# A change to a kernel

A Trainium2 kernel in Tile for eight cores. Each change is traced through the code before it is run; then its result is given, and at the end why.

## The inputs

From the reference program:

~~~python
kernel_name = 'mk_adaln_d1_jaxref_r4_19d30b'
~~~

The reference program's inputs, by name, type and shape, before any split over the cores:

~~~text
L0_attn_x: bfloat16 [1, 4096, 256]
L0_attn_W_attn: bfloat16 [256, 768]
L0_attn_W_proj: bfloat16 [256, 256]
L0_ffn_W: bfloat16 [256, 256]
L0_ffn_b: bfloat16 [256]
L0_ffn_lora_down: bfloat16 [4, 100]
L0_ffn_lora_up: bfloat16 [50, 4]
L0_ffn_down_aux: bfloat16 [100, 256]
L0_ffn_up_aux: bfloat16 [256, 50]
L0_c: bfloat16 [1, 256]
L0_wmod: bfloat16 [256, 1536]
~~~

## The kernel

This version passes the check below. Lines that stand in the diff are not repeated here, as marked.

~~~python
import math
import numpy as np
import concourse.bass as bass
# ... lines 4 to 9 stand in the diff
AF = mybir.ActivationFunctionType
OP = mybir.AluOpType
AX = mybir.AxisListType
GROUPS = [list(range(8))]
T, C, HD = 4096, 256, 16
NB = T // 128
NC = T // 512
SCALE = 0.25
SHIFT_RAW = 48.0 / SCALE
DEN_LIMIT = 1.0e37
def input_shard_spec():
    return {}
def kernel(tc: tile.TileContext, ins: dict, outs: list) -> None:
    nc = tc.nc
    out = outs[0]
    x = ins["L0_attn_x"]
    pid = nc.partition_id()
    import contextlib
    with contextlib.ExitStack() as es:
# ... lines 29 to 41 stand in the diff
        xv = x[0].rearrange("(b p) c -> p b c", p=128)
        wmod = const.tile([128, 2, 1536], BF, name="wmod")
        wmv = ins["L0_wmod"].rearrange("(k p) n -> p k n", p=128)
# ... lines 45 to 74 stand in the diff
                                fill=0.0, base=0, channel_multiplier=1)
        cmask = const.tile([128, 128], BF, name="cmask")
        nc.gpsimd.memset(cmask[:], 1.0)
        nc.gpsimd.affine_select(out=cmask[:], in_=cmask[:], pattern=[[1, 128]], compare_op=OP.is_ge,
                                fill=0.0, base=0, channel_multiplier=-1)
        mneg = const.tile([128, 128], BF, name="mneg")
        nc.gpsimd.memset(mneg[:], 0.0)
        nc.gpsimd.affine_select(out=mneg[:], in_=mneg[:], pattern=[[-1, 128]], compare_op=OP.is_ge,
                                fill=-1.0e30, base=0, channel_multiplier=1)
        onesh = const.tile([128, 2, 32], BF, name="onesh")
        nc.gpsimd.memset(onesh[:], 0.0)
        nc.gpsimd.memset(onesh[:, 0, 0:16], 1.0)
        nc.gpsimd.memset(onesh[:, 1, 16:32], 1.0)
        kbias = const.tile([128, 1], F32, name="kbias")
        krow = const.tile([128, 4], F32, name="krow")
        nc.gpsimd.memset(krow[:], 0.0)
        nc.gpsimd.affine_select(out=krow[:], in_=krow[:], pattern=[[-32, 4]], compare_op=OP.not_equal,
                                fill=1.0, base=-16, channel_multiplier=1)
        nc.vector.reduce_sum(kbias[:], krow[:], axis=AX.X)
        dt_tile = const.tile([128, 640], BF, name="dt")
        mp = [const.tile([128, 4, 128], BF, name=f"mp{i}") for i in range(2)]
        for t in mp:
            nc.gpsimd.memset(t[:], 0.0)
        vp = big.tile([128, NB, 64], BF, name="vp")
        nc.gpsimd.memset(vp[:], 0.0)
        dd = const.tile([128, 640], F32, name="dd")
        nc.gpsimd.iota(dd[:], pattern=[[1, 640]], base=-15, channel_multiplier=-1,
                       allow_small_or_imprecise_dtypes=True)
        u = const.tile([128, 640], F32, name="du")
        nc.vector.tensor_scalar(u[:], dd[:], 1e-9, 496.0, op0=OP.max, op1=OP.min)
        nc.scalar.activation(u[:], u[:], AF.Ln, scale=1.0 / 496.0)
        nc.scalar.activation(u[:], u[:], AF.Exp, scale=1.0 / math.e)
        nc.vector.tensor_scalar(u[:], u[:], -1.0, 1.0, op0=OP.mult, op1=OP.add)
        m1 = const.tile([128, 640], F32, name="dm1")
        nc.vector.tensor_scalar(m1[:], dd[:], 0.0, None, op0=OP.is_le)
        nc.vector.tensor_tensor(u[:], u[:], m1[:], op=OP.max)
        nc.vector.tensor_scalar(m1[:], dd[:], -15.0, None, op0=OP.is_ge)
        nc.vector.tensor_tensor(u[:], u[:], m1[:], op=OP.mult)
        nc.vector.tensor_scalar(m1[:], dd[:], 496.0, None, op0=OP.is_lt)
        nc.vector.tensor_tensor(dt_tile[:], u[:], m1[:], op=OP.mult)
        sg = const.tile([128, 2], F32, name="sg")
        nc.scalar.activation(sg[:], ccol[:], AF.Exp, scale=-1.0)
        nc.vector.tensor_scalar(sg[:], sg[:], 1.0, None, op0=OP.add)
        nc.vector.reciprocal(sg[:], sg[:])
        sl = const.tile([128, 2], F32, name="sl")
        nc.vector.tensor_tensor(sl[:], sg[:], ccol[:], op=OP.mult)
        s3 = const.tile([128, 2, 3], BF, name="s3")
        res = const.tile([128, 2], F32, name="res")
        nc.vector.tensor_copy(s3[:, :, 0], sl[:])
        nc.vector.tensor_tensor(res[:], sl[:], s3[:, :, 0], op=OP.subtract)
        nc.vector.tensor_copy(s3[:, :, 1], res[:])
        nc.vector.tensor_tensor(res[:], res[:], s3[:, :, 1], op=OP.subtract)
        nc.vector.tensor_copy(s3[:, :, 2], res[:])
        modp = prep_tile([128, 8, 3])
        for vi, v in enumerate((0, 1, 3, 4)):
            for cc in range(2):
                for k in range(2):
                    nc.tensor.matmul(modp[:, 2 * vi + cc, :], wmod[:, k, 256 * v + 128 * cc:256 * v + 128 * cc + 128],
                                     s3[:, k, :], start=(k == 0), stop=(k == 1))
        modc = const.tile([128, 4, 2], F32, name="modc")
        nc.vector.reduce_sum(modc[:].rearrange("p a b -> p (a b)"), modp[:], axis=AX.X)
        nc.vector.tensor_scalar(modc[:, 1::2, :], modc[:, 1::2, :], 1.0, None, op0=OP.add)
        sa_, ca_, sb_, cb_ = 0, 1, 2, 3
        wq = const.tile([128, 2, 128], BF, name="wq")
        wk = const.tile([128, 2, 128], BF, name="wk")
        nc.vector.memset(wq[:], 0.0)
        nc.vector.memset(wk[:], 0.0)
        for k in range(2):
            for t, w in ((0, wq), (1, wk)):
                for rep in range(2):
                    nc.vector.tensor_copy(
                        w[:, k, 64 * rep:64 * rep + 64].rearrange("p (h d) -> p h d", h=2)[:, :, 0:16],
                        wl[:, k, t, :].rearrange("p (h d) -> p h d", h=2))
# ... lines 148 to 182 stand in the diff
            mv = work.tile([128, 4, 2], F32, tag="mv", name="mv")
            for a in range(4):
# ... lines 185 to 195 stand in the diff
                    nc.tensor.transpose(tp[:, cc, 128 * a:128 * a + 128], xn[:, a, 128 * cc:128 * cc + 128], ident[:])
            for cc in range(2):
                if c < 2 and cc == 0:
                    nc.scalar.activation(hT[:, cc, 512 * c:512 * c + 512], tp[:, cc, :], AF.Identity,
                                         bias=modc[:, sa_, cc:cc + 1], scale=modc[:, ca_, cc:cc + 1])
# ... lines 201 to 211 stand in the diff
                    nc.tensor.matmul(v_[:, a, :], hT[:, k, 512 * c + 128 * a:512 * c + 128 * a + 128], wl[:, k, 2, :],
# ... lines 213 to 218 stand in the diff
                for a2 in range(4):
                    a = 4 * c + a2
                    kb = max(a - 1, 0)
                    g = 32 * h
                    nc.tensor.matmul(sp[:, a2, :], QT[g:g + 32, 128 * a:128 * a + 128],
                                     KT[g:g + 32, 128 * kb:128 * kb + 128], start=True, stop=(a != 0))
# ... lines 225 to 301 stand in the diff
            for a2 in range(4):
                a = 4 * c + a2
                nk = (a + 1) * 128
                for h in range(2):
                    parts = work.tile([128, 8], F32, tag="parts", name="parts")
                    g = 32 * h
                    nch = (nk + 511) // 512
                    for i in range(nch):
                        w = min(512, nk - 512 * i)
                        sp = prep_tile([128, 512])
                        lastp = i == nch - 1
                        nc.tensor.matmul(sp[:, 0:w], QT[g:g + 32, 128 * a:128 * a + 128],
                                         KT[g:g + 32, 512 * i:512 * i + w], start=True, stop=not lastp)
                        if lastp:
# ... lines 316 to 407 stand in the diff
            h2 = work.tile([128, 2, 128], BF, tag="h2", name="h2")
# ... lines 409 to 422 stand in the diff
~~~

## The check

Each version is built for the chip and then run in the instruction-level simulator with its race detector on. The run must end, and the outputs must be finite and agree with the reference within bounds. A version can fail by a data race, a semaphore race, a deadlock, NaN or inf, wrong values, a read of memory that it has not written, or a refusal by the build. The simulator fills memory that was never written with NaN and refuses most reads of bytes that still belong to an earlier tile. Tile gives a tile its slot at its first write; tiles of one tag take their slots in the order in which the code first writes them, while other ready work may be reordered; a deadlock over slots is found when the kernel is built.

## Change 1, to the kernel above

~~~diff
--- before.py
+++ after.py
@@ -4,6 +4,7 @@
 import concourse.tile as tile
 from concourse import mybir
 from concourse.kernels.custom_comms.mesh import tile_mesh_allgather_device, tile_mesh_alltoall_device
+ENG = mybir.EngineType
 F32 = mybir.dt.float32
 BF = mybir.dt.bfloat16
 I32 = mybir.dt.int32
@@ -29,13 +30,17 @@
         const = es.enter_context(tc.tile_pool(name="const", bufs=1))
         big = es.enter_context(tc.tile_pool(name="big", bufs=1))
         work = es.enter_context(tc.tile_pool(name="work", bufs=2))
-        ppool = es.enter_context(tc.tile_pool(name="ppool", bufs=3))
-        pdpool = es.enter_context(tc.tile_pool(name="pdpool", bufs=2))
-        spool = es.enter_context(tc.tile_pool(name="spsum", bufs=2, space=bass.MemoryType.PSUM))
+        ppool = es.enter_context(tc.tile_pool(name="ppool", bufs=6))
+        pdpool = es.enter_context(tc.tile_pool(name="pdpool", bufs=4))
+        spool = es.enter_context(tc.tile_pool(name="spsum", bufs=3, space=bass.MemoryType.PSUM))
         apool = es.enter_context(tc.tile_pool(name="apsum", bufs=1, space=bass.MemoryType.PSUM))
         prep = es.enter_context(tc.tile_pool(name="prep", bufs=1, space=bass.MemoryType.PSUM))
+        early = [True]
         def prep_tile(shape, dt=F32):
+            if early[0]:
+                return spool.tile(shape, dt, tag="S", name="prep")
             return prep.tile(shape, dt, tag="prep", name="prep")
+        nc.scalar.preload_act_table_set("natural_log_exp_and_others")
         ccol = const.tile([128, 2], BF, name="ccol")
         nc.sync.dma_start(out=ccol[:], in_=ins["L0_c"][0, :].rearrange("(k p) -> p k", p=128))
         xs = big.tile([128, NB, C], BF, name="xs")
@@ -45,30 +50,30 @@
         wl = const.tile([128, 2, 3, 32], BF, name="wl")
         wav = ins["L0_attn_W_attn"].rearrange("(k p) (t r c) -> p k t r c", p=128, t=3, r=8)
         nc.sync.dma_start(out=xs[:, 0:4, :], in_=xv[:, 0:4, :])
-        nc.scalar.dma_start(out=wmod[:, :, 0:512], in_=wmv[:, :, 0:512])
+        nc.sync.dma_start(out=wmod[:, :, 0:512], in_=wmv[:, :, 0:512])
         for k in range(2):
             nc.gpsimd.dma_start(out=wl[:, k], in_=wav[:, k, :, bass.ds(pid, 1), :])
         nc.sync.dma_start(out=xs[:, 4:8, :], in_=xv[:, 4:8, :])
-        nc.scalar.dma_start(out=wmod[:, :, 512:1536], in_=wmv[:, :, 512:1536])
+        nc.sync.dma_start(out=wmod[:, :, 512:1536], in_=wmv[:, :, 512:1536])
         for c in range(2, NC):
             nc.sync.dma_start(out=xs[:, 4 * c:4 * c + 4, :], in_=xv[:, 4 * c:4 * c + 4, :])
         xres = const.tile([128, 4, C], BF, name="xres")
         for p in range(4):
             nc.gpsimd.dma_start(out=xres[:, p, :], in_=x[0][bass.ds(pid * 128 + 1024 * p, 128), :])
         wp = const.tile([32, 8, C], BF, name="wp")
-        nc.scalar.dma_start(out=wp[:], in_=ins["L0_attn_W_proj"].rearrange("(r p) c -> p r c", p=32))
+        nc.sync.dma_start(out=wp[:], in_=ins["L0_attn_W_proj"].rearrange("(r p) c -> p r c", p=32))
         wf = const.tile([128, 2, C], BF, name="wf")
-        nc.scalar.dma_start(out=wf[:], in_=ins["L0_ffn_W"].rearrange("(k p) c -> p k c", p=128))
+        nc.sync.dma_start(out=wf[:], in_=ins["L0_ffn_W"].rearrange("(k p) c -> p k c", p=128))
         ld = const.tile([4, 100], BF, name="ld")
-        nc.scalar.dma_start(out=ld[:], in_=ins["L0_ffn_lora_down"][:, :])
+        nc.sync.dma_start(out=ld[:], in_=ins["L0_ffn_lora_down"][:, :])
         lu = const.tile([50, 4], BF, name="lu")
-        nc.scalar.dma_start(out=lu[:], in_=ins["L0_ffn_lora_up"][:, :])
+        nc.sync.dma_start(out=lu[:], in_=ins["L0_ffn_lora_up"][:, :])
         da = const.tile([100, C], BF, name="da")
-        nc.scalar.dma_start(out=da[:], in_=ins["L0_ffn_down_aux"][:, :])
+        nc.sync.dma_start(out=da[:], in_=ins["L0_ffn_down_aux"][:, :])
         ua = const.tile([128, 2, 50], BF, name="ua")
-        nc.scalar.dma_start(out=ua[:], in_=ins["L0_ffn_up_aux"].rearrange("(k p) c -> p k c", p=128))
+        nc.sync.dma_start(out=ua[:], in_=ins["L0_ffn_up_aux"].rearrange("(k p) c -> p k c", p=128))
         bB = const.tile([128, C], BF, name="bB")
-        nc.scalar.dma_start(out=bB[:], in_=ins["L0_ffn_b"].rearrange("(o c) -> o c", o=1).broadcast_to((128, C)))
+        nc.sync.dma_start(out=bB[:], in_=ins["L0_ffn_b"].rearrange("(o c) -> o c", o=1).broadcast_to((128, C)))
         ident = const.tile([128, 128], BF, name="ident")
         nc.gpsimd.memset(ident[:], 1.0)
         nc.gpsimd.affine_select(out=ident[:], in_=ident[:], pattern=[[-1, 128]], compare_op=OP.is_equal,
@@ -148,35 +153,32 @@
         hT = big.tile([128, 2, T], BF, name="hT")
         KT = big.tile([128, T], BF, name="KT")
         QT = big.tile([128, T], BF, name="QT")
-        Y = big.tile([32, 8, 4, 128], BF, name="Y")
-        dmax = const.tile([32, NC], F32, name="dmax")
-        def rstd_newton(var_ap, n, pool):
-            v = pool.tile([128, n], F32, tag="nv", name="nv")
-            y = pool.tile([128, n], F32, tag="ny", name="ny")
-            t = pool.tile([128, n], F32, tag="nt", name="nt")
-            nc.vector.tensor_scalar(v[:], var_ap, 1e-5, None, op0=OP.add)
-            nc.vector.tensor_scalar(y[:].bitcast(I32), v[:].bitcast(I32), 1, None, op0=OP.logical_shift_right)
-            nc.vector.tensor_scalar(y[:].bitcast(I32), y[:].bitcast(I32), -1.0, float(0x5F3759DF), op0=OP.mult, op1=OP.add)
-            for _ in range(3):
-                nc.vector.tensor_tensor(t[:], y[:], y[:], op=OP.mult)
-                nc.vector.scalar_tensor_tensor(t[:], t[:], -0.5, v[:], op0=OP.mult, op1=OP.mult)
-                nc.vector.scalar_tensor_tensor(y[:], t[:], 1.5, y[:], op0=OP.add, op1=OP.mult)
-            return y
+        dmax = const.tile([128, NC], F32, name="dmax")
+        eps = const.tile([128, 1], F32, name="eps")
+        nc.vector.memset(eps[:], 1e-5)
+        XF = C + 2
+        og = [const.tile([128, XF], BF, name=f"og{i}") for i in range(4)]
+        E = [big.tile([128, 8, XF], BF, name=f"E{i}") for i in range(4)]
+        def rstd_of(var_ap, n):
+            v = work.tile([128, n], F32, tag="nv", name="nv")
+            nc.scalar.activation(v[:], var_ap, AF.Ln, bias=eps[:])
+            nc.scalar.activation(v[:], v[:], AF.Exp, scale=-0.5)
+            return v
         def q_proj(c):
             qp = prep_tile([128, 512])
             for k in range(2):
                 nc.tensor.matmul(qp[:], wq[:, k, :], hT[:, k, 512 * c:512 * c + 512], start=(k == 0), stop=(k == 1))
             nc.vector.tensor_copy(QT[:, 512 * c:512 * c + 512], qp[:])
-        def place_max(c, mx, shift):
-            m = mp[c % 2]
-            ov = m[:].rearrange("p a (r h d) -> p a r h d", r=2, h=2)
+        def put_max(c, mx, shift):
+            ov = mp[c % 2][:].rearrange("p a (r h d) -> p a r h d", r=2, h=2)
             for rep in range(2):
                 nc.vector.tensor_scalar(ov[:, :, rep, :, 16], mx[:], -1.0, -shift, op0=OP.mult, op1=OP.add)
+        def place_max(c):
             qp = prep_tile([128, 512])
             for k in range(2):
                 nc.tensor.matmul(qp[:], wq[:, k, :], hT[:, k, 512 * c:512 * c + 512], start=(k == 0), stop=False)
             for a in range(4):
-                nc.tensor.matmul(qp[:, 128 * a:128 * a + 128], m[:, a, :], ident[:], start=False, stop=(a == 3))
+                nc.tensor.matmul(qp[:, 128 * a:128 * a + 128], mp[c % 2][:, a, :], ident[:], start=False, stop=(a == 3))
             nc.vector.tensor_copy(QT[:, 512 * c:512 * c + 512], qp[:])
         def prep_chunk(c):
             st = work.tile([128, 4, 6], F32, tag="st", name="st")
@@ -185,11 +187,22 @@
                 nc.vector.bn_stats(st[:, a, :], xs[:, 4 * c + a, :])
             for a in range(4):
                 nc.vector.bn_aggr(mv[:, a, :], st[:, a, :])
-            rs = rstd_newton(mv[:, :, 1], 4, work)
+            yield
+            rs = rstd_of(mv[:, :, 1], 4)
             xn = work.tile([128, 4, C], BF, tag="xn", name="xn")
-            for a in range(4):
-                nc.vector.tensor_scalar(xn[:, a, :], xs[:, 4 * c + a, :], mv[:, a, 0:1], rs[:, a:a + 1],
-                                        op0=OP.subtract, op1=OP.mult)
+            if c < 2:
+                for a in range(4):
+                    nc.vector.tensor_scalar(xn[:, a, :], xs[:, 4 * c + a, :], mv[:, a, 0:1], rs[:, a:a + 1],
+                                            op0=OP.subtract, op1=OP.mult)
+            else:
+                nmr = work.tile([128, 4], F32, tag="nmr", name="nmr")
+                nc.vector.scalar_tensor_tensor(nmr[:], mv[:, :, 0], -1.0, rs[:], op0=OP.mult, op1=OP.mult)
+                for a in range(4):
+                    nc.gpsimd.tensor_scalar(xn[:, a, :], xs[:, 4 * c + a, :], rs[:, a:a + 1], nmr[:, a:a + 1],
+                                            op0=OP.mult, op1=OP.add)
+                yield
+                yield
+            yield
             tp = prep_tile([128, 2, 512], BF)
             for cc in range(2):
                 for a in range(4):
@@ -201,11 +214,17 @@
                 else:
                     nc.vector.tensor_scalar(hT[:, cc, 512 * c:512 * c + 512], tp[:, cc, :],
                                             modc[:, ca_, cc:cc + 1], modc[:, sa_, cc:cc + 1], op0=OP.mult, op1=OP.add)
+            yield
             kp = prep_tile([128, 512])
             for k in range(2):
                 nc.tensor.matmul(kp[:], wk[:, k, :], hT[:, k, 512 * c:512 * c + 512], start=(k == 0), stop=(k == 1))
-            nc.vector.tensor_scalar(KT[:, 512 * c:512 * c + 512], kp[:], kbias[:], None, op0=OP.add)
+            if c < 2:
+                nc.scalar.activation(KT[:, 512 * c:512 * c + 512], kp[:], AF.Identity, bias=kbias[:])
+            else:
+                nc.vector.tensor_scalar(KT[:, 512 * c:512 * c + 512], kp[:], kbias[:], None, op0=OP.add)
+            yield
             q_proj(c)
+            yield
             v_ = prep_tile([128, 4, 32])
             for a in range(4):
                 for k in range(2):
@@ -213,6 +232,7 @@
                                      start=(k == 0), stop=(k == 1))
             nc.vector.tensor_copy(vp[:, 4 * c:4 * c + 4, :].rearrange("p a (h d) -> p a h d", h=4)[:, :, 0:4:3, :],
                                   v_[:].rearrange("p a (h d) -> p a h d", h=2))
+            yield
             mx = work.tile([128, 4, 2], F32, tag="mx", name="mx")
             for h in range(2):
                 sp = prep_tile([128, 4, 128])
@@ -225,77 +245,134 @@
                     if a == 0:
                         nc.tensor.matmul(sp[:, a2, :], ident[:], mneg[:], start=False, stop=True)
                 nc.vector.reduce_max(mx[:, :, h], sp[:], axis=AX.X)
-            place_max(c, mx, SHIFT_RAW)
-        def units_of(c):
-            banks = []
+                if h == 0:
+                    yield
+            put_max(c, mx, SHIFT_RAW)
+            yield
+            place_max(c)
+            yield
+        def tiles_of(c):
             d = 4 * c
-            for h in range(2):
-                banks.append([(d, h, 0, 512, 0)])
-            for h in range(2):
-                banks.append([(d + 1, h, 128, 384, 0), (d + 3, h, 384, 128, 384)])
-            for h in range(2):
-                banks.append([(d + 2, h, 256, 256, 0)])
-            for b in range(d - 1, -1, -1):
-                for h in range(2):
-                    banks.append([(b, h, 0, 512, 0)])
-            return banks
-        def attn_chunk(c):
-            banks = units_of(c)
-            acc = apool.tile([64, 512], F32, tag="acc", name="acc")
-            nband = min(4 * c, 4)
-            last_bank = len(banks) - 1
-            n_y = 8 + 2 * nband
-            y_seen = 0
-            den_total = sum(len(bk) for bk in banks)
-            den_seen = 0
-            groups6 = [banks[i:i + 6] for i in range(0, len(banks), 6)]
-            for grp in groups6:
-                P = ppool.tile([128, 6, 512], BF, tag="P", name="P")
-                for half in range(0, len(grp), 3):
-                    tri = grp[half:half + 3]
-                    S = spool.tile([128, 3, 512], F32, tag="S", name="S")
-                    for j, bank in enumerate(tri):
-                        for (b, h, q0, w, col) in bank:
-                            g = 32 * h + 64 * (b % 2)
-                            nc.tensor.matmul(S[:, j, col:col + w], KT[g:g + 32, 128 * b:128 * b + 128],
-                                             QT[g:g + 32, 512 * c + q0:512 * c + 512] if w + q0 == 512 else
-                                             QT[g:g + 32, 512 * c + q0:512 * c + q0 + w],
-                                             start=True, stop=True)
-                    widths = [sum(u[3] for u in bank) for bank in tri]
-                    j = 0
-                    while j < len(tri):
-                        j2 = j
-                        while j2 + 1 < len(tri) and widths[j2 + 1] == widths[j]:
-                            j2 += 1
-                        nc.scalar.activation(P[:, half + j:half + j2 + 1, 0:widths[j]], S[:, j:j2 + 1, 0:widths[j]],
-                                             AF.Exp, scale=SCALE)
-                        j = j2 + 1
-                PD = None
-                for j, bank in enumerate(grp):
-                    for (b, h, q0, w, col) in bank:
-                        diag = b >= 4 * c
-                        if diag:
-                            nc.vector.tensor_tensor(P[:, j, col:col + 128], P[:, j, col:col + 128], cmask[:], op=OP.mult)
-                        nc.tensor.matmul(acc[0:32, q0:q0 + w], onesh[:, h, :], P[:, j, col:col + w],
-                                         start=(den_seen == 0), stop=(den_seen == den_total - 1))
-                        den_seen += 1
-                        off = 512 * c + q0 - 128 * b
-                        wb = min(w, 640 - off)
-                        if wb > 0:
-                            if PD is None:
-                                PD = pdpool.tile([128, 6, 512], BF, tag="PD", name="PD")
-                            nc.vector.tensor_tensor(PD[:, j, col:col + wb], P[:, j, col:col + wb],
-                                                    dt_tile[:, off:off + wb], op=OP.mult)
-                            y_seen += 1
-                            nc.tensor.matmul(acc[32:64, q0:q0 + wb],
-                                             vp[:, b, 32 * h:32 * h + 32], PD[:, j, col:col + wb],
-                                             start=(y_seen == 1), stop=(y_seen == n_y))
-            nc.vector.reduce_max(dmax[:, c:c + 1], acc[0:32, :], axis=AX.X)
-            rc = work.tile([32, 512], F32, tag="rc", name="rc")
-            nc.vector.reciprocal(rc[:], acc[0:32, :])
-            s0 = 4 * (c % 2)
-            nc.vector.tensor_tensor(Y[:, s0:s0 + 4, c // 2, :], acc[32:64, :].rearrange("p (s j) -> p s j", s=4),
-                                    rc[:].rearrange("p (s j) -> p s j", s=4), op=OP.mult)
+            res = [[(d, 0, 512, 0)], [(d + 1, 128, 384, 0), (d + 3, 384, 128, 384)], [(d + 2, 256, 256, 0)]]
+            res += [[(b, 0, 512, 0)] for b in range(d - 1, -1, -1)]
+            return res
+        class Tile_:
+            pass
+        def attention(chunks, bg, on_chunk_end):
+            tl = []
+            for c in chunks:
+                units = tiles_of(c)
+                for i, u in enumerate(units):
+                    t = Tile_()
+                    t.c, t.i, t.u, t.last = c, i, u, i == len(units) - 1
+                    t.w = sum(x[2] for x in u)
+                    tl.append(t)
+                nden = [0] * 4
+                for t in tl[-len(units):]:
+                    t.den, t.y = [], []
+                    for h in range(2):
+                        for (b, q0, w, col) in t.u:
+                            off = 512 * c + q0 - 128 * b
+                            wb = max(0, min(w, 640 - off))
+                            for i in range(w // 128):
+                                sb = q0 // 128 + i
+                                t.den.append([sb, h, col + 128 * i, nden[sb] == 0, False])
+                                nden[sb] += 1
+                            for i in range(wb // 128):
+                                sb = q0 // 128 + i
+                                t.y.append([sb, h, col + 128 * i, b, False, False])
+                seen = set()
+                for t in reversed(tl[-len(units):]):
+                    for es_ in (t.y, t.den):
+                        for e in reversed(es_):
+                            if e[0] not in seen:
+                                seen.add(e[0])
+                                e[-1] = True
+            n = len(tl)
+            accs = {}
+            def qk(t):
+                t.S = spool.tile([128, 2, 512], F32, tag="S", name="S")
+                for (b, q0, w, col) in t.u:
+                    for h in range(2):
+                        g = 32 * h
+                        nc.tensor.matmul(t.S[:, h, col:col + w], KT[g:g + 32, 128 * b:128 * b + 128],
+                                         QT[g:g + 32, 512 * t.c + q0:512 * t.c + q0 + w], start=True, stop=True)
+            def exp(t):
+                t.P = ppool.tile([128, 2, 512], BF, tag="P", name="P")
+                nc.scalar.activation(t.P[:, :, 0:t.w], t.S[:, :, 0:t.w], AF.Exp, scale=SCALE)
+            def select(t):
+                for (b, q0, w, col) in t.u:
+                    if b >= 4 * t.c:
+                        nc.gpsimd.affine_select(out=t.P[:, :, col:col + 128], in_=t.P[:, :, col:col + 128],
+                                                pattern=[[0, 2], [1, 128]], compare_op=OP.is_ge, fill=0.0, base=0,
+                                                channel_multiplier=-1)
+            def decay(t):
+                if not t.y:
+                    return
+                t.PD = pdpool.tile([128, 2, 512], BF, tag="PD", name="PD")
+                for (b, q0, w, col) in t.u:
+                    off = 512 * t.c + q0 - 128 * b
+                    wb = max(0, min(w, 640 - off))
+                    if wb:
+                        nc.vector.tensor_tensor(t.PD[:, :, col:col + wb], t.P[:, :, col:col + wb],
+                                                dt_tile[:, off:off + wb].unsqueeze(1).broadcast_to((128, 2, wb)), op=OP.mult)
+            def den(t):
+                if t.c not in accs:
+                    accs[t.c] = apool.tile([128, 2, 128], F32, tag="acc", name="acc")
+                for (sb, h, col, st, sp) in t.den:
+                    nc.tensor.matmul(accs[t.c][32 * sb:32 * sb + 32, 0, :], onesh[:, h, :], t.P[:, h, col:col + 128],
+                                     start=st, stop=sp)
+            def yv(t):
+                for (sb, h, col, b, st, sp) in t.y:
+                    nc.tensor.matmul(accs[t.c][32 * sb:32 * sb + 32, 1, :], vp[:, b, 32 * h:32 * h + 32],
+                                     t.PD[:, h, col:col + 128], start=st, stop=sp)
+            def finish(c):
+                acc = accs[c]
+                ds = work.tile([128, 128], F32, tag="ds", name="ds")
+                ys = work.tile([128, 128], F32, tag="ys", name="ys")
+                nc.vector.tensor_copy(ds[:], acc[:, 0, :])
+                nc.vector.tensor_copy(ys[:], acc[:, 1, :])
+                nc.vector.reduce_max(dmax[:, c:c + 1], ds[:], axis=AX.X)
+                nc.vector.reciprocal(ds[:], ds[:])
+                for i in range(4):
+                    nc.vector.tensor_tensor(Y[c // 2][:, 4 * (c % 2) + i, :], ys[32 * i:32 * i + 32, :],
+                                            ds[32 * i:32 * i + 32, :], op=OP.mult)
+            LA = 2
+            for t in range(-LA, n + 4):
+                if 0 <= t < n:
+                    exp(tl[t])
+                if 0 <= t + LA < n:
+                    if tl[t + LA].i == 0:
+                        bg.need(tl[t + LA].c)
+                    qk(tl[t + LA])
+                if 0 <= t < n:
+                    select(tl[t])
+                if 0 <= t - 3 < n:
+                    den(tl[t - 3])
+                    yv(tl[t - 3])
+                    if tl[t - 3].last:
+                        finish(tl[t - 3].c)
+                        on_chunk_end(tl[t - 3].c)
+                bg.step()
+                if 0 <= t - 1 < n:
+                    decay(tl[t - 1])
+        class Background:
+            def __init__(self):
+                self.q = []
+            def add(self, gen, key=None):
+                self.q.append((gen, key))
+            def step(self):
+                if self.q:
+                    try:
+                        next(self.q[0][0])
+                    except StopIteration:
+                        self.q.pop(0)
+            def need(self, key):
+                while any(k == key for _, k in self.q):
+                    self.step()
+            def drain(self):
+                while self.q:
+                    self.step()
         def true_max_chunk(c):
             q_proj(c)
             mx = work.tile([128, 4, 2], F32, tag="mx", name="mx")
@@ -316,92 +393,88 @@
                             nc.tensor.matmul(sp[:, w - 128:w], ident[:], mneg[:], start=False, stop=True)
                         nc.vector.reduce_max(parts[:, i:i + 1], sp[:, 0:w], axis=AX.X)
                     nc.vector.reduce_max(mx[:, a2, h:h + 1], parts[:, 0:nch], axis=AX.X)
-            place_max(c, mx, 0.0)
-        prep_chunk(0)
-        prep_chunk(1)
-        for c in range(NC):
-            attn_chunk(c)
-            if c + 2 < NC:
-                prep_chunk(c + 2)
-        bad = const.tile([32, NC], F32, name="bad")
-        nc.vector.tensor_scalar(bad[:], dmax[:], DEN_LIMIT, None, op0=OP.is_gt)
-        badr = const.tile([32, 1], BF, name="badr")
-        nc.vector.reduce_max(badr[:], bad[:], axis=AX.X)
-        fp = prep_tile([1, 1])
-        nc.tensor.matmul(fp[:], badr[:], cmask[0:32, 127:128], start=True, stop=True)
-        flag = const.tile([1, 1], I32, name="flag")
-        nc.vector.tensor_copy(flag[:], fp[:])
-        fv = nc.values_load(flag[0:1, 0:1], min_val=0, max_val=32) if hasattr(nc, "values_load") else nc.value_load(flag[0:1, 0:1])
-        with tc.If(fv > 0):
-            for c in range(NC):
-                true_max_chunk(c)
-                attn_chunk(c)
+            put_max(c, mx, 0.0)
+            place_max(c)
+        Y = [big.tile([32, 8, 128], BF, name=f"Y{p}") for p in range(4)]
+        YR = [big.tile([32, 8, 128], BF, name=f"YR{p}") for p in range(4)]
         gB = const.tile([128, 2, C], F32, name="gB")
-        for gi, v in enumerate((2, 5)):
-            gp = prep_tile([128, C])
-            n = 0
+        wpg = const.tile([32, 8, C], BF, name="wpg")
+        biasB = const.tile([128, C], F32, name="biasB")
+        weT = const.tile([128, 2, C], BF, name="weT")
+        def weights():
+            for gi, v in enumerate((2, 5)):
+                gp = prep_tile([128, C])
+                n = 0
+                for k in range(2):
+                    for t in range(3):
+                        nc.tensor.matmul(gp[:], s3[:, k, t:t + 1].broadcast_to((128, 128)),
+                                         wmod[:, k, 256 * v:256 * v + 256], start=(n == 0), stop=(n == 5))
+                        n += 1
+                sgn = work.tile([128, C], F32, tag="sgn", name="sgn")
+                ab = work.tile([128, C], F32, tag="ab", name="ab")
+                nc.vector.tensor_scalar(sgn[:], gp[:], 0.0, 2.0, op0=OP.is_ge, op1=OP.mult)
+                nc.vector.tensor_scalar(sgn[:], sgn[:], -1.0, None, op0=OP.add)
+                nc.vector.tensor_tensor(ab[:], gp[:], sgn[:], op=OP.mult)
+                nc.vector.scalar_tensor_tensor(gB[:, gi, :], ab[:], 0.25, sgn[:], op0=OP.max, op1=OP.mult)
+                yield
+            nc.vector.tensor_tensor(biasB[:], bB[:], gB[:, 1, :], op=OP.mult)
+            for r in range(0, 8, 2):
+                nc.gpsimd.tensor_tensor(wpg[:, r:r + 2, :], wp[:, r:r + 2, :],
+                                        gB[0:32, 0:1, :].broadcast_to((32, 2, C)), op=OP.mult)
+                yield
+            ldT = const.tile([100, 4], BF, name="ldT")
+            t_ = prep_tile([100, 4], BF)
+            nc.tensor.transpose(t_[:], ld[:], ident[0:4, 0:4])
+            nc.vector.tensor_copy(ldT[:], t_[:])
+            yield
+            luT = const.tile([4, 50], BF, name="luT")
+            t_ = prep_tile([4, 50], BF)
+            nc.tensor.transpose(t_[:], lu[:], ident[0:50, 0:50])
+            nc.vector.tensor_copy(luT[:], t_[:])
+            yield
+            uaT = const.tile([50, C], BF, name="uaT")
+            t_ = prep_tile([50, C], BF)
             for k in range(2):
-                for t in range(3):
-                    nc.tensor.matmul(gp[:], s3[:, k, t:t + 1].broadcast_to((128, 128)), wmod[:, k, 256 * v:256 * v + 256],
-                                     start=(n == 0), stop=(n == 5))
-                    n += 1
-            sgn = work.tile([128, C], F32, tag="sgn", name="sgn")
-            nc.vector.tensor_scalar(sgn[:], gp[:], 0.0, 2.0, op0=OP.is_ge, op1=OP.mult)
-            nc.vector.tensor_scalar(sgn[:], sgn[:], -1.0, None, op0=OP.add)
-            ab = work.tile([128, C], F32, tag="ab", name="ab")
-            nc.vector.tensor_tensor(ab[:], gp[:], sgn[:], op=OP.mult)
-            nc.vector.scalar_tensor_tensor(gB[:, gi, :], ab[:], 0.25, sgn[:], op0=OP.max, op1=OP.mult)
-        wpg = const.tile([32, 8, C], BF, name="wpg")
-        nc.vector.tensor_tensor(wpg[:], wp[:], gB[0:32, 0:1, :].broadcast_to((32, 8, C)), op=OP.mult)
-        biasB = const.tile([128, C], F32, name="biasB")
-        nc.vector.tensor_tensor(biasB[:], bB[:], gB[:, 1, :], op=OP.mult)
-        ldT = const.tile([100, 4], BF, name="ldT")
-        t_ = prep_tile([100, 4], BF)
-        nc.tensor.transpose(t_[:], ld[:], ident[0:4, 0:4])
-        nc.vector.tensor_copy(ldT[:], t_[:])
-        luT = const.tile([4, 50], BF, name="luT")
-        t_ = prep_tile([4, 50], BF)
-        nc.tensor.transpose(t_[:], lu[:], ident[0:50, 0:50])
-        nc.vector.tensor_copy(luT[:], t_[:])
-        uaT = const.tile([50, C], BF, name="uaT")
-        t_ = prep_tile([50, C], BF)
-        for k in range(2):
-            nc.tensor.transpose(t_[:, 128 * k:128 * k + 128], ua[:, k, :], ident[:])
-        nc.vector.tensor_copy(uaT[:], t_[:])
-        t1p = prep_tile([4, C])
-        nc.tensor.matmul(t1p[:], ldT[:], da[:], start=True, stop=True)
-        t1 = const.tile([4, C], BF, name="t1")
-        nc.vector.tensor_copy(t1[:], t1p[:])
-        t2p = prep_tile([50, C])
-        nc.tensor.matmul(t2p[:], luT[:], t1[:], start=True, stop=True)
-        t2 = const.tile([50, C], BF, name="t2")
-        nc.vector.tensor_copy(t2[:], t2p[:])
-        weT = const.tile([128, 2, C], BF, name="weT")
-        for k in range(2):
-            wps = prep_tile([128, C])
-            nc.tensor.matmul(wps[:], t2[:, 128 * k:128 * k + 128], uaT[:], start=True, stop=False)
-            for k2 in range(2):
-                nc.tensor.matmul(wps[:, 128 * k2:128 * k2 + 128], wf[:, k2, 128 * k:128 * k + 128], ident[:],
-                                 start=False, stop=(k2 == 1))
-            nc.vector.tensor_tensor(weT[:, k, :], wps[:], gB[:, 1, :], op=OP.mult)
-        YR = big.tile([32, 8, 4, 128], BF, name="YR")
-        tile_mesh_alltoall_device(tc, YR[:].rearrange("p r a j -> p r (a j)"), Y[:].rearrange("p r a j -> p r (a j)"),
-                                  replica_groups=GROUPS)
-        og = big.tile([128, 4, C], BF, name="og")
-        for p in range(4):
-            xp = spool.tile([128, C], F32, tag="S", name="xp")
+                nc.tensor.transpose(t_[:, 128 * k:128 * k + 128], ua[:, k, :], ident[:])
+            nc.vector.tensor_copy(uaT[:], t_[:])
+            yield
+            t1p = prep_tile([4, C])
+            nc.tensor.matmul(t1p[:], ldT[:], da[:], start=True, stop=True)
+            t1 = const.tile([4, C], BF, name="t1")
+            nc.vector.tensor_copy(t1[:], t1p[:])
+            yield
+            t2p = prep_tile([50, C])
+            nc.tensor.matmul(t2p[:], luT[:], t1[:], start=True, stop=True)
+            t2 = const.tile([50, C], BF, name="t2")
+            nc.vector.tensor_copy(t2[:], t2p[:])
+            yield
+            for k in range(2):
+                wps = prep_tile([128, C])
+                nc.tensor.matmul(wps[:], t2[:, 128 * k:128 * k + 128], uaT[:], start=True, stop=False)
+                for k2 in range(2):
+                    nc.tensor.matmul(wps[:, 128 * k2:128 * k2 + 128], wf[:, k2, 128 * k:128 * k + 128], ident[:],
+                                     start=False, stop=(k2 == 1))
+                nc.vector.tensor_tensor(weT[:, k, :], wps[:], gB[:, 1, :], op=OP.mult)
+                yield
+        def exchange(p):
+            tile_mesh_alltoall_device(tc, YR[p][:], Y[p][:], replica_groups=GROUPS)
+        def epilogue(p):
+            xp = prep_tile([128, C])
             for r in range(8):
-                nc.tensor.matmul(xp[:], YR[:, r, p, :], wpg[:, r, :], start=(r == 0), stop=False)
+                nc.tensor.matmul(xp[:], YR[p][:, r, :], wpg[:, r, :], start=(r == 0), stop=False)
             nc.tensor.matmul(xp[:], ident[:], xres[:, p, :], start=False, stop=True)
             st = work.tile([128, 6], F32, tag="st2", name="st2")
             mv = work.tile([128, 2], F32, tag="mv2", name="mv2")
             nc.vector.bn_stats(st[:], xp[:])
             nc.vector.bn_aggr(mv[:], st[:])
-            rs = rstd_newton(mv[:, 1:2], 1, work)
+            yield
+            rs = rstd_of(mv[:, 1:2], 1)
+            yield
             xn = work.tile([128, C], BF, tag="xn2", name="xn2")
             nc.vector.tensor_scalar(xn[:], xp[:], mv[:, 0:1], rs[:], op0=OP.subtract, op1=OP.mult)
             x1b = work.tile([128, C], F32, tag="x1b", name="x1b")
             nc.vector.tensor_tensor(x1b[:], xp[:], biasB[:], op=OP.add)
+            yield
             tp = prep_tile([128, 2, 128], BF)
             for cc in range(2):
                 nc.tensor.transpose(tp[:, cc, :], xn[:, 128 * cc:128 * cc + 128], ident[:])
@@ -409,14 +482,64 @@
             for cc in range(2):
                 nc.vector.tensor_scalar(h2[:, cc, :], tp[:, cc, :], modc[:, cb_, cc:cc + 1], modc[:, sb_, cc:cc + 1],
                                         op0=OP.mult, op1=OP.add)
-            fo = spool.tile([128, C], F32, tag="S", name="fo")
+            yield
+            fo = prep_tile([128, C])
             for cc in range(2):
                 nc.tensor.matmul(fo[:], h2[:, cc, :], weT[:, cc, :], start=(cc == 0), stop=(cc == 1))
-            nc.vector.tensor_tensor(og[:, p, :], fo[:], x1b[:], op=OP.add)
-        E = big.tile([128, 8, 4, C], BF, name="E")
-        tile_mesh_allgather_device(tc, E[:].rearrange("p r a c -> p r (a c)"), og[:].rearrange("p a c -> p (a c)"),
-                                   "R p f -> S p R f", replica_groups=GROUPS)
+            nc.vector.tensor_tensor(og[p][:, 0:C], fo[:], x1b[:], op=OP.add)
+            if p == 3:
+                bad = work.tile([128, NC], F32, tag="bad", name="bad")
+                nc.vector.tensor_scalar(bad[:], dmax[:], DEN_LIMIT, None, op0=OP.is_gt)
+                nc.vector.reduce_max(og[p][:, C:C + 1], bad[:], axis=AX.X)
+            yield
         ov = out[0].rearrange("(a r j) c -> j r a c", a=4, r=8)
-        engs = [nc.sync, nc.scalar, nc.sync, nc.scalar]
-        for p in range(4):
-            engs[p].dma_start(out=ov[:, :, p, :], in_=E[:, :, p, :])
+        def gather(p):
+            w = XF if p == 3 else C
+            tile_mesh_allgather_device(tc, E[p][:, :, 0:w], og[p][:, 0:w], "R p f -> S p R f", replica_groups=GROUPS)
+            nc.sync.dma_start(out=ov[:, 0:4, p, :], in_=E[p][:, 0:4, 0:C])
+            nc.sync.dma_start(out=ov[:, 4:8, p, :], in_=E[p][:, 4:8, 0:C])
+        def piece(p):
+            yield from epilogue(p)
+            gather(p)
+        for t in og:
+            nc.vector.memset(t[:, C:XF], 0.0)
+        bg = Background()
+        with tc.manual_schedule(engines={ENG.PE, ENG.Activation, ENG.DVE, ENG.Pool}):
+            for c in range(2):
+                for _ in prep_chunk(c):
+                    pass
+            early[0] = False
+            def on_end(c):
+                if c % 2 == 1:
+                    exchange(c // 2)
+                    if c < NC - 1:
+                        bg.add(piece(c // 2))
+            bg.add(prep_chunk(2), 2)
+            bg.add(prep_chunk(3), 3)
+            bg.add(prep_chunk(4), 4)
+            bg.add(weights())
+            for c in range(5, NC):
+                bg.add(prep_chunk(c), c)
+            attention(range(NC), bg, on_end)
+            bg.drain()
+            early[0] = True
+            for _ in epilogue(3):
+                pass
+            gather(3)
+        fl = const.tile([128, 1], BF, name="fl")
+        nc.vector.reduce_max(fl[:], E[3][:, :, C], axis=AX.X)
+        fp = prep_tile([1, 1])
+        nc.tensor.matmul(fp[:], fl[:], cmask[:, 127:128], start=True, stop=True)
+        flag = const.tile([1, 1], I32, name="flag")
+        nc.vector.tensor_copy(flag[:], fp[:])
+        fv = nc.values_load(flag[0:1, 0:1], min_val=0, max_val=128)
+        with tc.If(fv > 0):
+            early[0] = False
+            for c in range(NC):
+                true_max_chunk(c)
+            attention(range(NC), Background(), lambda c: None)
+            for p in range(4):
+                exchange(p)
+                for _ in epilogue(p):
+                    pass
+                gather(p)
~~~

### Trace

1. Hunks in order.
 - `ENG` alias.
 - Pools: `ppool` 6, `pdpool` 4, `spsum` 3 bufs. `prep_tile` goes to tag `S` while `early[0]`. ACT table preload.
 - Scalar DMAs move to `nc.sync`.
 - `Y` split per p. `dmax` becomes `[128, NC]`; `eps` is new, `og` and `E` become one tile per p; rstd uses Ln/Exp.
 - `place_max` split into `put_max` and `place_max`.
 - `prep_chunk` becomes a generator, with xn on Pool for c >= 2 and KT on ACT for c < 2.
 - Attention becomes a software pipeline over `S [128,2,512]`, `P`, `PD` and one `acc [128,2,128]`.
 - `exchange`, `epilogue` and `gather` are per piece. The overflow flag rides in column C of `og[3]`.
 - Main body sits under `manual_schedule`; the fallback `If` comes last.

2. PSUM space. `S` is 2*512*4 = 4096 bytes, two banks, times 3 bufs = 6. `acc` is 1024 bytes, padded to one bank. `prep` is at most 2048 bytes, one bank. The sum is 8 banks of 8. SBUF: E 4*8*258*2 = 16512 bytes, Y and YR 8 KiB each, P 12 KiB, PD 8 KiB, xs and hT 16 KiB each, KT and QT 8 KiB each; far below the limit.

3. Slots of `S`. Iteration -2 issues qk(0), -1 issues qk(1), 0 issues exp(0) and then qk(2): three slots. Iteration 1 issues exp(1), then qk(3) into the slot of tile 0, whose only reader, exp(0), is earlier. A middle trip t has exp(t), then qk(t+2) over tile t-1. No cycle forms in program order.

4. Slots of `P` and `PD`. P(t) lives from exp(t) to `den(tl[t - 3])` three trips later, so at most four are live when a new one is written, against 6. PD(t-1) is written at the end of trip t and read by yv at trip t+2; at most two or three are live, against 4. `range(-LA, n + 4)` ends at t = n+3, and the last den needs t-3 = n-1, so the tail drains.

5. Could `prep` with one buffer deadlock across yields, with four engines held in written order? In `epilogue`, `xp` lives over two yields, but `bg.step` advances only `self.q[0]`, and attention itself uses only `S` and `acc`. `x1b` reads `xp` before `tp` is written; h2 reads `tp` before `fo`. In `prep_chunk` each prep tile is read out before the next one. `acc`: `finish(c)` is issued in the trip of the chunk's last den; the next chunk's first den is one trip later. Every slot waits only on earlier instructions.

6. Does background work arrive before its reader? `bg.need(tl[t + LA].c)` steps until `prep_chunk(c)` has left the queue, before qk. The order is 2, 3, 4, weights, 5, 6, 7, then pieces as `on_end` adds them, so `wpg`, `weT` and `biasB` precede every epilogue. Chunks 0 and 1 run fully beforehand.

7. Written bits of `acc`. For c = 0, tile 0 is (0,0,512,0): its den matmuls for sb 0..3, h = 0 have start True at partitions 0, 32, 64, 96; all others are False. y entries never start. Does y add to stale data in columns 128..255? The Trainium skill's PSUM page says a first matmul clears the bits of the whole 2 KiB bank over its quadrants. `den(t)` precedes `yv(t)` on PE, so the first y finds clear bits and overwrites. The first tile has q0 = 0, w = 512, off = 0, wb = 512, so all four quadrants receive y. The second clear, h = 1, does not exist because `nden[sb]` is then 1. The reversed walk tests `t.y` before `t.den`, matching y being issued last, so each quadrant gets one final stop.

8. Row tiles of qk. g = 0 writes `S[:, 0]`, g = 32 writes `S[:, 1]`; each is 2 KiB, its own bank. The split tile (d+1, then d+3 at col 384) returns to the same bank with the same row tile. The row-tile collision that the PSUM page describes is thus avoided.

9. Widths. c = 1, b = 3: off 128, wb 512; b = 0: off 512, wb 128. c = 2, b = 3: off 640, wb 0, so there is no PD and no y. Every wb is a multiple of 128, and only written PD columns are read. exp reads `0:t.w`, with t.w 512, 512, 256, all written by qk.

10. Masking. `affine_select` with pattern `[[0, 2], [1, 128]]` and channel -1 keeps j >= p, as `cmask` did, on Pool over SBUF. decay(t-1) and den(t-3) come after select.

11. `finish`. ds and ys are SBUF copies; both inputs of each product start at partition 32*i, the same quadrant, so neither the held-pair hang nor the differing-partition refusal applies. Destination index 4*(c % 2)+i in Y[c // 2] is token block 1024*(c//2)+128*(4*(c%2)+i), which matches `ov` and the `xres` rows.

12. New arithmetic. Ln(var + 1e-5), then Exp(-0.5·) is rstd. For Pool, xs*rs + (-mean*rs) equals the old form, all in SBUF. x1b, ab and bn_stats take one PSUM input each. `wpg` on Pool reads SBUF only.

13. Flag. `og[3]` column C is written by `reduce_max` and column C+1 by memset; E[3] gets w = XF, so `E[3][:, :, C]` is filled by the gather. Column 127 of `cmask` is all ones, so the sum is at most 128, matching `max_val=128`. Shared by all cores, it makes them take the same branch. `dmax` has all NC columns before epilogue(3).

14. Unseen code. The two mesh collectives (strided E slice, repeated calls, use in `manual_schedule` and in `If`), `preload_act_table_set` and `values_load` without its former `hasattr` guard are not printed. On printed lines every core issues exchange and gather in the same order, each after its local producer, so no cross-core cycle shows.

15. Weighing. No fault follows from the printed lines. The riskiest access is y accumulating into `acc[:, 1, :]` without any start; it is closed by the first den with `nden[sb] == 0` clearing that bank and quadrant ahead of `yv` on PE. The remaining doubt lies in the collectives under the manual schedule and in the `If`. The forecast is a pass.

Verdict before the run: it passes the check (chance of passing: 73 in 100).

### Result

The version passed the check.

## Why change 1 passed

A near version deadlocked:

~~~text
concourse.bass_interp.DeadlockException: Deadlock detected!
Tile acc_557 (needed by I-558, InstMatmult from kernel.py::324) is waiting for a slot of tag 'acc' (without tag= or offset=, a tile's tag is its name) of pool 'apsum' (bufs=1); all of that tag's slots are held by acc_475.
If the tiles on a line above must be live at the same time, raise bufs= for their tag or give some of them another tag.
Core 0, ins I-559, InstMatmult from kernel.py::324 deadlocked waiting for instruction I-558, InstMatmult from kernel.py::324 to start in instruction I-559
[cut]
~~~

From that version to this one:

~~~diff
--- before.py
+++ after.py
@@ -268,5 +268,5 @@
                     t.w = sum(x[2] for x in u)
                     tl.append(t)
-                nden, ny = [0] * 4, [0] * 4
+                nden = [0] * 4
                 for t in tl[-len(units):]:
                     t.den, t.y = [], []
@@ -281,10 +281,9 @@
                             for i in range(wb // 128):
                                 sb = q0 // 128 + i
-                                t.y.append([sb, h, col + 128 * i, b, ny[sb] == 0, False])
-                                ny[sb] += 1
-                for key in ("den", "y"):
-                    seen = set()
-                    for t in reversed(tl[-len(units):]):
-                        for e in reversed(getattr(t, key)):
+                                t.y.append([sb, h, col + 128 * i, b, False, False])
+                seen = set()
+                for t in reversed(tl[-len(units):]):
+                    for es_ in (t.y, t.den):
+                        for e in reversed(es_):
                             if e[0] not in seen:
                                 seen.add(e[0])
@@ -349,7 +348,6 @@
                 if 0 <= t < n:
                     select(tl[t])
-                if 0 <= t - 2 < n:
-                    den(tl[t - 2])
                 if 0 <= t - 3 < n:
+                    den(tl[t - 3])
                     yv(tl[t - 3])
                     if tl[t - 3].last:
~~~

The change pipelines attention across chunks, with one buffer for tag `acc` (`bufs=1`). It could most easily break where one chunk's accumulator must be released before the next one's first matmul, because the engines are held in written order by `tc.manual_schedule`.

`den` creates the tile. In this version `den(tl[t - 3])` and `yv(tl[t - 3])` run in the same trip, and `finish` follows at once when `tl[t - 3].last`. The next chunk's first `den` therefore comes one trip after every use of the old tile.

The near version called `den(tl[t - 2])` before `yv(tl[t - 3])`. In the trip where tile t-3 is the last of chunk c, tile t-2 is the first of chunk c+1. Its `den` needs a new `acc` while the old one still awaits `yv` and `finish`, which are written later in that trip.

The message fits: `acc_557` waits for a slot of `acc` and all are held by `acc_475`. The chunk numbers are not printed, but only `den` makes an `acc` tile and `accs` keeps one per chunk, so two `acc` tiles can meet only at a chunk boundary. The deciding rule, one slot freed only by the old tile's last access, comes from the message and the code.

The other hunks drop y's `start` flags and leave one final `stop` per quadrant for den and y together. That two groups open at once in one bank and quadrant cannot both clear it is the PSUM page's rule; this message does not test it.

On a chip. No chip run of this version is shown, and a pass in the simulator leaves that open.

The trace in hindsight. Step 5 decided it: `finish(c)` falls in the trip of the chunk's last den, and "the next chunk's first den is one trip later". The near version's message confirms that this was the tight place.

Step 15 instead names y without `start` as the riskiest access. Step 7's reasoning for that holds by the PSUM page.

Step 4 is loose in "at most two or three are live": PD(t-1) is written at the end of trip t and read at trip t+2, before that trip's own decay, so at most two are live at a write. The four buffers cover it anyway.

Step 14's doubts about the collectives, the preload and `values_load` rested on code not printed. The pass settles that they build; whether the `If` arm ran is not shown.

To carry over. When a software pipeline spans chunks that share a one-buffer accumulator under a fixed engine order, check at the chunk boundary that the old tile's last matmul and its readout are written before the new tile's first matmul.
